# A change to a kernel

A Trainium2 kernel in Tile for eight cores. Each change is traced through the code before it is run; then its result is given, and at the end why.

## The inputs

From the reference program:

~~~python
kernel_name = 'mk_prb_d1_jaxref_r4_2d5e0e'
~~~

The reference program's inputs, by name, type and shape, before any split over the cores:

~~~text
L0_attn_x: bfloat16 [2, 2048, 512]
L0_attn_Wq: bfloat16 [16, 32, 32]
L0_attn_Wdkv: bfloat16 [16, 128, 32]
L0_attn_Wuk: bfloat16 [16, 128, 32]
L0_attn_Wuv: bfloat16 [16, 128, 32]
L0_attn_ln_g: bfloat16 [16, 128]
L0_attn_ln_b: bfloat16 [16, 128]
L0_attn_Wo_h: bfloat16 [16, 32, 32]
L0_attn_Wo: bfloat16 [512, 512]
L0_attn_bo: bfloat16 [512]
L0_ffn_gate_w: bfloat16 [512, 8]
L0_ffn_gate_b: bfloat16 [8]
L0_ffn_expert_w: bfloat16 [8, 512, 512]
L0_ffn_expert_b: bfloat16 [8, 512]
~~~

## The kernel

This version passes the check below.

~~~python
import math
import concourse.bass as bass
from concourse import mybir
F32 = mybir.dt.float32
BF = mybir.dt.bfloat16
AF = mybir.ActivationFunctionType
ALU = mybir.AluOpType
AX = mybir.AxisListType
ET = mybir.EngineType
RG = [list(range(8))]
EPS = 1e-5
def input_shard_spec():
    hd = ("core_a", "core_b")
    return {
        "L0_attn_x": ("hbm", None, None),
        "L0_attn_Wq": (hd, None, None),
        "L0_attn_Wdkv": (hd, None, None),
        "L0_attn_Wuk": (hd, None, None),
        "L0_attn_Wuv": (hd, None, None),
        "L0_attn_ln_g": (hd, None),
        "L0_attn_ln_b": (hd, None),
        "L0_attn_Wo_h": (hd, None, None),
    }
def kernel(tc, ins, outs):
    from contextlib import ExitStack
    with ExitStack() as ctx:
        _body(ctx, tc, ins, outs)
def _body(ctx, tc, ins, outs):
    nc = tc.nc
    x = ins["L0_attn_x"]
    out = outs[0]
    const = ctx.enter_context(tc.sbuf_pool(name="const", bufs=1))
    work = ctx.enter_context(tc.sbuf_pool(name="work", bufs=3))
    pp = ctx.enter_context(tc.sbuf_pool(name="pp", bufs=8))
    ps_sc = ctx.enter_context(tc.psum_pool(name="ps_sc", bufs=3))
    ps_acc = ctx.enter_context(tc.psum_pool(name="ps_acc", bufs=1))
    ps_f = ctx.enter_context(tc.psum_pool(name="ps_f", bufs=1))
    xb = [const.tile([128, 4, 512], BF, name=f"xb{c}") for c in range(4)]
    def load_xb(c, eng=None, n0=0, n1=4):
        (eng or nc.sync).dma_start(
            out=xb[c][:, n0:n1, :],
            in_=x[0, 512 * c + 128 * n0 : 512 * c + 128 * n1, :].rearrange("(n p) d -> p n d", p=128),
        )
    def wload(name, pat, shape, eng=None):
        t = const.tile(shape, BF, name=name)
        (eng or nc.sync).dma_start(out=t[:], in_=pat)
        return t
    load_xb(0, nc.sync, 0, 2)
    pid = nc.partition_id()
    bsel = pid % 2
    gsel = pid // 2
    xo_all = const.tile([128, 4, 512], BF, name="xo_all")
    nc.scalar.dma_start(
        out=xo_all[:].rearrange("p c (o d) -> p c o d", o=1),
        in_=x[0, :, :].rearrange("(c g p) d -> p c g d", c=4, p=128)[:, :, bass.ds(gsel, 1), :],
    )
    nc.scalar.preload_act_table_set("natural_log_exp_and_others")
    wd = wload("wd", ins["L0_attn_Wdkv"][:, :, :].rearrange("h l d -> l h d"), [128, 4, 32])
    g4 = wload("g4", ins["L0_attn_ln_g"][:, :], [4, 128])
    load_xb(0, nc.sync, 2, 4)
    wuk = wload("wuk", ins["L0_attn_Wuk"][:, :, :].rearrange("h l d -> l h d"), [128, 4, 32])
    wq = wload("wq", ins["L0_attn_Wq"][:, :, :].rearrange("h i j -> (h i) j"), [128, 32])
    wuv = wload("wuv", ins["L0_attn_Wuv"][:, :, :].rearrange("h l d -> l h d"), [128, 4, 32])
    woh = wload("woh", ins["L0_attn_Wo_h"][:, :, :].rearrange("h i j -> (h i) j"), [128, 32])
    b4 = wload("b4", ins["L0_attn_ln_b"][:, :], [4, 128])
    load_xb(1)
    bo = wload("bo", ins["L0_attn_bo"][:].partition_broadcast(128), [128, 512])
    gw = wload("gw", ins["L0_ffn_gate_w"][:, :].rearrange("(k p) e -> p k e", p=128), [128, 4, 8])
    gb = wload("gb", ins["L0_ffn_gate_b"][:].partition_broadcast(128), [128, 8])
    we = [None] * 8
    be = [None] * 8
    ew = ins["L0_ffn_expert_w"]
    def load_we(e):
        we[e] = wload(f"we{e}", ew[e, :, :].rearrange("(k p) o -> p k o", p=128), [128, 4, 512])
        be[e] = wload(f"be{e}", ins["L0_ffn_expert_b"][e, :].partition_broadcast(128), [128, 512])
    load_we(0)
    def bulk_loads():
        nonlocal wo
        gate = const.tile([128, 24], F32, name="bulk_gate")
        nc.sync.dma_start(out=gate[:], in_=mr[:].rearrange("p n k -> p (n k)"))
        load_we(1)
        load_we(2)
        load_xb(2)
        load_we(3)
        load_we(4)
        wo = wload("wo", ins["L0_attn_Wo"][:, :].rearrange("(n p) f -> p n f", p=128), [128, 4, 512])
        load_we(5)
        load_we(6)
        load_xb(3)
        load_we(7)
    wo = None
    ctx.enter_context(tc.manual_schedule(engines={ET.PE, ET.Activation, ET.DVE, ET.Pool, ET.SP}))
    ident = const.tile([128, 128], BF, name="ident")
    nc.gpsimd.memset(ident[:], 0.0)
    nc.gpsimd.affine_select(
        out=ident[:], in_=ident[:], compare_op=ALU.not_equal, fill=1.0, base=0,
        pattern=[[-1, 128]], channel_multiplier=1,
    )
    epst = const.tile([128, 1], F32, name="epst")
    nc.vector.memset(epst[:], EPS)
    bm = const.tile([128, 128], BF, name="bm")
    nc.vector.memset(bm[:], 0.0)
    bm4 = const.tile([128, 4], BF, name="bm4")
    nc.vector.memset(bm4[:], 0.0)
    for h in range(4):
        nc.vector.memset(bm[32 * h : 32 * h + 32, 32 * h : 32 * h + 32], 1.0)
        nc.vector.memset(bm4[32 * h : 32 * h + 32, h : h + 1], 1.0)
    ones = const.tile([128, 128], BF, name="ones")
    nc.vector.memset(ones[:], 1.0)
    cen = const.tile([128, 128], BF, name="cen")
    nc.vector.tensor_scalar(cen[:], ident[:], 1.0, -1.0 / 128, ALU.mult, ALU.add)
    xnT = const.tile([128, 2048], BF, name="xnT")
    kT = const.tile([128, 2048], BF, name="kT")
    qT = const.tile([128, 2048], BF, name="qT")
    V = const.tile([128, 16, 4, 33], BF, name="V")
    mv = const.tile([128, 4, 2], F32, name="mv")
    rr = const.tile([128, 4], F32, name="rr")
    rl = const.tile([128, 4], F32, name="rl")
    mvo = const.tile([128, 3, 2], F32, name="mvo")
    rlo = const.tile([128, 3], F32, name="rlo")
    mro = const.tile([128, 3, 2], F32, name="mro")
    mre = const.tile([128, 8, 6], F32, name="mre")
    mr = const.tile([128, 12, 2], F32, name="mr")
    xn = const.tile([128, 16, 128], BF, name="xn")
    kk = const.tile([128, 16, 4, 32], BF, name="kk")
    pr = const.tile([128, 2048], BF, name="pr")
    snd = [const.tile([128, 8, 128], BF, name=f"snd{e}") for e in range(4)]
    rcv = [const.tile([128, 8, 128], BF, name=f"rcv{e}") for e in range(4)]
    res = [const.tile([128, 512], BF, name=f"res{e}") for e in range(4)]
    evr = [const.tile([128, 8, 512], BF, name=f"evr{e}") for e in range(4)]
    def scratch():
        return ps_sc.tile([128, 2, 512], F32, name="sc", tag="sc")
    def sF():
        return ps_f.tile([128, 512], F32, name="ft", tag="ft")[:]
    def sA():
        return ps_acc.tile([128, 512], F32, name="acc", tag="acc")[:]
    def sS():
        return scratch()[:, 0, :]
    def st_stats(n):
        st = work.tile([128, 6], F32, name="st")
        nc.vector.bn_stats(st[:], xb[n // 4][:, n % 4, :])
        nc.vector.bn_aggr(mv[:, n, :], st[:])
    def st_rsq(n0, n1):
        nc.scalar.activation(rl[:, n0:n1], mv[:, n0:n1, 1], AF.Ln, bias=epst[:])
        nc.scalar.activation(rr[:, n0:n1], rl[:, n0:n1], AF.Exp, scale=-0.5)
    def so_stats(c):
        st = work.tile([128, 6], F32, name="st")
        nc.vector.bn_stats(st[:], xo_all[:, c, :])
        nc.vector.bn_aggr(mvo[:, c - 1, :], st[:])
    def so_rsq():
        nc.vector.tensor_copy(mro[:, :, 0], mvo[:, :, 0])
        nc.scalar.activation(rlo[:], mvo[:, :, 1], AF.Ln, bias=epst[:])
        nc.scalar.activation(mro[:, :, 1], rlo[:], AF.Exp, scale=-0.5)
    def so_gather():
        with tc.collective(replica_groups=RG, shared_outs=[mre[:]], sems=1) as cc:
            (sem,) = cc.sems
            inc = cc.remote_dma_broadcast_einops(
                mre[:], mro[:].rearrange("p c k -> p (c k)"), remote_sem=sem, repeat="R p f -> S p R f"
            )
            cc.wait_inc(sem, inc, acquire=[mre[:]])
    def so_pick():
        nc.vector.tensor_copy(
            mr[:].rearrange("p (c g) k -> p g c k", c=3),
            mre[:].rearrange("p (g b) (c k) -> p g b c k", b=2, c=3)[:, :, bass.ds(bsel, 1), :, :].rearrange(
                "p g b c k -> p g (b c) k"
            ),
        )
    def st_xn(n0, n1, eng=None):
        for n in range(n0, n1):
            m_, r_ = (mv[:, n, 0:1], rr[:, n : n + 1]) if n < 4 else (mr[:, n - 4, 0:1], mr[:, n - 4, 1:2])
            (eng or nc.vector).tensor_scalar(
                xn[:, n, :], xb[n // 4][:, n % 4, bass.ds(gsel * 128, 128)], m_, r_,
                ALU.subtract, ALU.mult,
            )
    def st_B(n0, n1, bank, cp=None):
        t = bank.bitcast(BF)
        for n in range(n0, n1):
            nc.tensor.transpose(t[:, 128 * (n - n0) : 128 * (n - n0) + 128], xn[:, n, :], ident[:])
        return lambda: (cp or nc.vector.tensor_copy)(xnT[:, 128 * n0 : 128 * n1], t[:, 0 : 128 * (n1 - n0)])
    def st_C1(n0, n1, bank):
        cs = slice(128 * n0, 128 * n1)
        t = bank[:, 0 : 128 * (n1 - n0)]
        nc.tensor.matmul(t, Gb[:], xnT[:, cs], start=True, stop=True)
        return lambda: nc.vector.tensor_tensor(pr[:, cs], t, xnT[:, cs], ALU.mult)
    def st_C2(n0, n1, bank, cp=None):
        cs = slice(128 * n0, 128 * n1)
        t = bank[:, 0 : 128 * (n1 - n0)]
        nc.tensor.matmul(t, Qb[:], xnT[:, cs], start=True, stop=True)
        return lambda: (cp or nc.vector.tensor_copy)(qT[:, cs], t)
    vcs = {}
    def st_D(n0, n1, bank):
        m = 4 * (n1 - n0)
        for n in range(n0, n1):
            nc.tensor.matmul(
                bank[:, 4 * (n - n0) : 4 * (n - n0) + 4], pr[:, 128 * n : 128 * n + 128], bm4[:],
                start=True, stop=True,
            )
        def post():
            vc = work.tile([128, 16], F32, name="vc")
            nc.vector.tensor_scalar(vc[:, 0:m], bank[:, 0:m], 0.0, EPS, ALU.max, ALU.add)
            vcs[n0] = vc
        return post
    rks = {}
    def st_rk(n0, n1):
        m = 4 * (n1 - n0)
        vl = work.tile([128, 16], F32, name="vl")
        rk = work.tile([128, 16], F32, name="rk")
        nc.scalar.activation(vl[:, 0:m], vcs[n0][:, 0:m], AF.Ln)
        nc.scalar.activation(rk[:, 0:m], vl[:, 0:m], AF.Exp, scale=-0.5)
        rks[n0] = rk
    def st_kk(n0, n1, eng):
        m = 4 * (n1 - n0)
        eng.tensor_tensor(
            kk[:, n0:n1, :, :].rearrange("p n h d -> p (n h) d"),
            xn[:, n0:n1, :].rearrange("p n (h d) -> p (n h) d", h=4),
            rks[n0][:, 0:m].unsqueeze(2).broadcast_to([128, m, 32]), ALU.mult,
        )
    def st_E(n0, n1, bank, cp=None):
        t = bank.bitcast(BF)
        for n in range(n0, n1):
            nc.tensor.transpose(
                t[:, 128 * (n - n0) : 128 * (n - n0) + 128],
                kk[:, n, :, :].rearrange("p h d -> p (h d)"), ident[:],
            )
        return lambda: (cp or nc.vector.tensor_copy)(kT[:, 128 * n0 : 128 * n1], t[:, 0 : 128 * (n1 - n0)])
    def st_F(n0, n1, bank, cp=None):
        m = n1 - n0
        for n in range(n0, n1):
            nc.tensor.matmul(
                bank[:, 128 * (n - n0) : 128 * (n - n0) + 128], kT[:, 128 * n : 128 * n + 128], Nb[:],
                start=True, stop=True,
            )
        return lambda: (cp or nc.vector.tensor_copy)(
            V[:, n0:n1, :, 0:32], bank[:, 0 : 128 * m].rearrange("p (n h e) -> p n h e", n=m, h=4)
        )
    def scores(u, j, sa, sb):
        for i in range(2):
            kt = 2 * j + i
            q0 = 256 * u + (128 if (j == u and i == 1) else 0)
            n = 256 * (u + 1) - q0
            for h in range(4):
                hs = slice(32 * h, 32 * h + 32)
                nc.tensor.matmul(
                    (sa, sb)[h // 2][:, h % 2, 256 * i : 256 * i + n],
                    kT[hs, 128 * kt : 128 * kt + 128], qT[hs, q0 : q0 + n],
                    start=True, stop=True, tile_position=(32 * h, 0),
                )
    def exps(u, j, sa, sb, mid=None):
        W = 512 if j < u else 384
        P = []
        for s_ in (sa, sb):
            if mid and s_ is sb:
                mid()
            t = pp.tile([128, 2, 512], BF, name="P", tag="P")
            nc.scalar.activation(t[:, :, 0:W], s_[:, :, 0:W], AF.Exp)
            P.append(t)
        if j == u:
            for t in P:
                v = t[:].rearrange("p h (i c) -> p h i c", i=2)[:, :, :, 0:128]
                nc.gpsimd.affine_select(
                    out=v, in_=v, pattern=[[0, 2], [0, 2], [1, 128]], compare_op=ALU.is_ge, fill=0.0,
                    base=0, channel_multiplier=-1,
                )
        return P
    groups = [(u, j) for u in range(8) for j in [u] + list(range(u))]
    G = len(groups)
    SA = {}
    SB = {}
    P = {}
    own = {}
    S8 = const.tile([128, 8], F32, name="S8")
    def gate_sum(bank):
        for k in range(4):
            nc.tensor.matmul(bank[:, 0:8], ones[:], gw[:, k, :], start=(k == 0), stop=(k == 3))
        return lambda: nc.vector.tensor_copy(S8[:], bank[:, 0:8])
    def own_x(c):
        xo = xo_all[:, c, :]
        acc = const.tile([128, 512], F32, name=f"facc{c}")
        nc.gpsimd.tensor_tensor(acc[:], xo, bo[:], ALU.add)
        own[c] = dict(xo=xo, acc=acc)
    def own_n(c):
        if c == 0:
            mo = const.tile([128, 2], F32, name="mo0")
            nc.vector.tensor_copy(mo[:, 0:1], mv[:, :, 0][:, bass.ds(gsel, 1)])
            nc.vector.tensor_copy(mo[:, 1:2], rr[:, bass.ds(gsel, 1)])
            mo = mo[:]
        else:
            mo = mro[:, c - 1, :]
        xno = const.tile([128, 512], BF, name=f"xno{c}")
        nc.vector.tensor_scalar(xno[:], own[c]["xo"], mo[:, 0:1], mo[:, 1:2], ALU.subtract, ALU.mult)
        own[c].update(mo=mo, xno=xno[:])
    def own_T(c, key, bank, cp=None):
        t = bank.bitcast(BF)
        for k in range(4):
            nc.tensor.transpose(t[:, 128 * k : 128 * k + 128], own[c][key][:, 128 * k : 128 * k + 128], ident[:])
        d = const.tile([128, 512], BF, name=f"{key}T{c}")
        own[c][key + "T"] = d
        return lambda: (cp or nc.vector.tensor_copy)(d[:], t[:, 0:512])
    def own_gate(c, bank):
        rT, mo = own[c]["xoT"], own[c]["mo"]
        for k in range(4):
            nc.tensor.matmul(
                bank[:, 0:8], rT[:, 128 * k : 128 * k + 128], gw[:, k, :], start=(k == 0), stop=(k == 3)
            )
        lg = work.tile([128, 8], F32, name="lg")
        own[c]["lg"] = lg
        return lambda: nc.vector.scalar_tensor_tensor(
            lg[:], S8[:], mo[:, 0:1], bank[:, 0:8], ALU.mult, ALU.subtract
        )
    def own_top2(c):
        lg, mo = own[c]["lg"], own[c]["mo"]
        nr = work.tile([128, 1], F32, name="nr")
        nc.vector.tensor_scalar(nr[:], mo[:, 1:2], -1.0, None, ALU.mult)
        lg2 = work.tile([128, 8], F32, name="lg2")
        nc.vector.scalar_tensor_tensor(lg2[:], lg[:], nr[:], gb[:], ALU.mult, ALU.add)
        m8 = work.tile([128, 8], F32, name="m8")
        nc.vector.max(m8[:], lg2[:])
        w = const.tile([128, 8], F32, name=f"w{c}")
        nc.vector.tensor_scalar(w[:], lg2[:], m8[:, 1:2], 0.5, ALU.is_ge, ALU.mult)
        own[c]["w"] = w
    ft = {}
    def ffn_mm(c, e, ks):
        if 0 in ks:
            ft[(c, e)] = sF()
        t = ft[(c, e)]
        xT = own[c]["xnoT"]
        for k in ks:
            nc.tensor.matmul(t, xT[:, 128 * k : 128 * k + 128], we[e][:, k, :], start=(k == 0), stop=(k == 3))
    def ffn_post(c, e):
        t = ft.pop((c, e))
        acc = own[c]["acc"]
        z = work.tile([128, 512], BF, name="z")
        nc.vector.tensor_tensor(z[:], t, be[e][:], ALU.add)
        y = work.tile([128, 512], BF, name="y")
        nc.vector.tensor_scalar(y[:], z[:], 0.0, own[c]["w"][:, e : e + 1], ALU.max, ALU.mult)
        nc.gpsimd.tensor_tensor(acc[:], acc[:], y[:], ALU.add)
    woT = const.tile([128, 4, 512], BF, name="woT")
    def prep_wo(k, bank):
        t = bank.bitcast(BF)
        for n in range(4):
            nc.tensor.transpose(t[:, 128 * n : 128 * n + 128], wo[:, n, 128 * k : 128 * k + 128], ident[:])
        return lambda: nc.vector.tensor_copy(woT[:, k, :], t[:, 0:512])
    def pv(u, j, P_, acc, first):
        for i in range(2):
            kt = 2 * j + i
            for h in range(4):
                for qb in range(2):
                    if j == u and i == 1:
                        if qb == 0:
                            continue
                        c0 = 256
                    else:
                        c0 = 256 * i + 128 * qb
                    nc.tensor.matmul(
                        acc[:, qb, h, :], P_[h // 2][:, h % 2, c0 : c0 + 128], V[:, kt, h, :],
                        start=(first and i == 0 and h == 0 and qb == 0), stop=(j == u - 1 or u == 0),
                        skip_group_check=True,
                    )
    fo = {}
    def finish_dve(u, acc):
        rd = work.tile([128, 8], F32, name="rd")
        av = acc.rearrange("p b h e -> p (b h) e")
        nc.vector.reciprocal(rd[:], av[:, :, 32])
        o = work.tile([128, 8, 32], BF, name="o")
        nc.vector.tensor_tensor(
            o[:], av[:, :, 0:32], rd[:].unsqueeze(2).broadcast_to([128, 8, 32]), ALU.mult
        )
        fo[u] = o
    def finish_T(u, bank):
        t = bank.bitcast(BF)
        of = fo[u][:].rearrange("p (b h) e -> p b (h e)", b=2)
        for b in range(2):
            nc.tensor.transpose(t[:, 128 * b : 128 * b + 128], of[:, b, :], ident[:])
        h = 2 * (u % 2)
        return lambda: nc.vector.tensor_scalar(
            snd[u // 2][:].rearrange("p (g b) q -> p g b q", b=2)[:, h : h + 2, bass.ds(bsel, 1), :],
            t[:, 0:256].rearrange("p (g b q) -> p g b q", g=2, b=1),
            cvT[:], None, ALU.add,
        )
    def exchange(e):
        with tc.collective(replica_groups=RG, shared_outs=[rcv[e][:]], sems=1) as cc:
            (sem,) = cc.sems
            inc = cc.remote_dma_broadcast_einops(
                rcv[e][:], snd[e][:].rearrange("p s q -> p (s q)"), remote_sem=sem,
                rearrange="R p (S q) -> S p R q",
            )
            cc.wait_inc(sem, inc, acquire=[rcv[e][:]])
    def outproj(e, bank):
        rv = rcv[e][:].rearrange("p (g b) q -> p g b q", b=2)
        for g in range(4):
            nc.tensor.matmul(
                bank, rv[:, g, bass.ds(bsel, 1), :].rearrange("p b q -> p (b q)"), woT[:, g, :],
                start=(g == 0), stop=(g == 3),
            )
        return lambda: nc.vector.tensor_tensor(res[e][:], bank, own[e]["acc"][:], ALU.add)
    def gather(e):
        with tc.collective(replica_groups=RG, shared_outs=[evr[e][:]], sems=1) as cc:
            (sem,) = cc.sems
            inc = cc.remote_dma_broadcast_einops(
                evr[e][:], res[e][:], remote_sem=sem, repeat="R p f -> S p R f"
            )
            cc.wait_inc(sem, inc, acquire=[evr[e][:]])
        for b in range(2):
            nc.sync.dma_start(
                out=out[b, 512 * e : 512 * e + 512, :].rearrange("(g q) d -> q g d", q=128),
                in_=evr[e][:].rearrange("p (g b) d -> p g b d", b=2)[:, :, b, :],
            )
    nc.gpsimd.memset(V[:, :, :, 32:33], 1.0)
    for e in range(4):
        nc.gpsimd.memset(snd[e][:], 0.0)
    st_stats(0)
    st_stats(1)
    st_rsq(0, 2)
    p = sF()
    nc.tensor.matmul(p[:, 0:128], cen[:], wd[:].rearrange("p h d -> p (h d)"), start=True, stop=True)
    wc = const.tile([128, 128], BF, name="wc")
    nc.scalar.copy(wc[:], p[:, 0:128])
    p2 = sA()
    nc.tensor.matmul(p2[:, 0:4], g4[:], ident[0:4, 0:4], start=True, stop=True)
    gbT = const.tile([128, 8], BF, name="gbT")
    nc.scalar.copy(gbT[:, 0:4], p2[:, 0:4])
    st_xn(0, 2)
    def masked(bank, lhsT, rhs, name, scale=1.0):
        nc.tensor.matmul(bank[:, 0:128], lhsT, rhs, start=True, stop=True)
        t = const.tile([128, 128], BF, name=name)
        nc.vector.scalar_tensor_tensor(t[:], bank[:, 0:128], scale, bm[:], ALU.mult, ALU.mult)
        return t
    def blk(src, name):
        t = const.tile([128, 4, 32], BF, name=name)
        nc.gpsimd.tensor_tensor(
            t[:], src[:].unsqueeze(1).broadcast_to([128, 4, 32]),
            bm[:].rearrange("p (h d) -> p h d", h=4), ALU.mult,
        )
        return t[:].rearrange("p h d -> p (h d)")
    def transp(bank, src, name):
        qb = bank.bitcast(BF)
        nc.tensor.transpose(qb[:, 0:128], src, ident[:])
        t = const.tile([128, 128], BF, name=name)
        nc.scalar.copy(t[:], qb[:, 0:128])
        return t
    wq_b = blk(wq, "wq_b")
    woh_b = blk(woh, "woh_b")
    Gb = masked(sS(), wc[:], wc[:], "Gb", 1.0 / 128)
    b = st_B(0, 2, sS(), nc.scalar.copy)
    wcg = const.tile([128, 4, 32], BF, name="wcg")
    nc.vector.tensor_tensor(
        wcg[:], wc[:].rearrange("p (h d) -> p h d", h=4),
        gbT[:, 0:4].unsqueeze(2).broadcast_to([128, 4, 32]), ALU.mult,
    )
    wcgf = wcg[:].rearrange("p h d -> p (h d)")
    b()
    st_stats(2)
    wqT = transp(sS(), wq_b, "wqT")
    T1 = masked(sA(), wuk[:].rearrange("p h d -> p (h d)"), wcgf, "T1")
    b = st_C1(0, 2, sF())
    b()
    st_stats(3)
    q = sS()
    nc.tensor.matmul(q[:, 0:128], wqT[:], T1[:], start=True, stop=True)
    Qb = const.tile([128, 128], BF, name="Qb")
    nc.scalar.mul(Qb[:], q[:, 0:128], 1.0 / math.sqrt(128.0))
    b = st_D(0, 2, sS())
    b()
    st_rk(0, 2)
    b = st_C2(0, 2, sS(), nc.scalar.copy)
    b()
    st_rsq(2, 4)
    so_stats(1)
    st_kk(0, 2, nc.vector)
    b = st_E(0, 2, sF())
    st_xn(2, 4)
    b()
    so_stats(2)
    SA[0] = scratch()
    SB[0] = scratch()
    scores(*groups[0], SA[0], SB[0])
    so_stats(3)
    def mid0():
        so_rsq()
        so_gather()
    P[0] = exps(*groups[0], SA[0], SB[0], mid0)
    b = st_B(2, 4, sA())
    b()
    T2 = masked(sF(), wuv[:].rearrange("p h d -> p (h d)"), wcgf, "T2")
    b = st_C1(2, 4, sS())
    b()
    b = st_C2(2, 4, sA())
    b()
    b = st_D(2, 4, sF())
    b()
    st_rk(2, 4)
    wohT = transp(sS(), woh_b, "wohT")
    own_x(0)
    own_n(0)
    st_kk(2, 4, nc.vector)
    b = st_E(2, 4, sA())
    b()
    so_pick()
    bulk_loads()
    st_xn(4, 8)
    q = sF()
    nc.tensor.matmul(q[:, 0:128], T2[:], wohT[:], start=True, stop=True)
    nc.tensor.matmul(q[:, 128:132], b4[:], ident[0:4, 0:4], start=True, stop=True)
    Nb = const.tile([128, 128], BF, name="Nb")
    nc.vector.tensor_copy(Nb[:], q[:, 0:128])
    nc.vector.tensor_copy(gbT[:, 4:8], q[:, 128:132])
    cvT = const.tile([128, 1], F32, name="cvT")
    bwb = const.tile([128, 1], BF, name="bwb")
    def bias_col1(bank):
        nc.tensor.matmul(bank[:, 0:4], wuv[:].rearrange("p h d -> p (h d)"), gbT[:, 4:8], start=True, stop=True)
        def post():
            bws = const.tile([128, 4], F32, name="bws")
            nc.vector.tensor_tensor(bws[:], bank[:, 0:4], bm4[:], ALU.mult)
            bw1 = const.tile([128, 1], F32, name="bw1")
            nc.vector.reduce_sum(bw1[:], bws[:], axis=AX.X)
            nc.vector.tensor_copy(bwb[:], bw1[:])
        return post
    def bias_col2(bank):
        nc.tensor.matmul(bank[:, 0:1], wohT[:], bwb[:], start=True, stop=True)
        return lambda: nc.vector.tensor_copy(cvT[:], bank[:, 0:1])
    ex = {g: [] for g in range(G + 2)}
    pre = {g: [] for g in range(G + 2)}
    dv = {g: [] for g in range(G + 2)}
    ac = {g: [] for g in range(G + 2)}
    po = {g: [] for g in range(G + 2)}
    rx = {0: [], 1: [], 2: []}
    ap_ = {g: [] for g in range(G + 2)}
    rx[0] += [lambda k: st_B(4, 8, k), lambda k: st_F(0, 4, k)]
    ex[0] += [lambda k: st_C1(4, 8, k), lambda k: st_C2(4, 8, k)]
    rx[1] += [lambda k: st_E(4, 8, k), bias_col1]
    ap_[1] += [lambda: st_rk(4, 8)]
    pre[1] += [lambda: st_kk(4, 8, nc.vector)]
    ex[1] += [lambda k: own_T(0, "xno", k), lambda k: own_T(0, "xo", k)]
    rx[2] += [bias_col2, lambda k: st_F(4, 8, k), gate_sum, lambda k: own_gate(0, k)]
    dv[2] += [lambda: own_top2(0)]
    dv[2] += [lambda: st_xn(8, 12)]
    ex[4] += [lambda k: st_B(8, 12, k)]
    ex[5] += [lambda k: st_C1(8, 12, k)]
    ex[6] += [lambda k: st_C2(8, 12, k)]
    ex[7] += [lambda k: st_D(8, 12, k)]
    ap_[8] += [lambda: st_rk(8, 12)]
    pre[8] += [lambda: st_kk(8, 12, nc.vector)]
    ex[8] += [lambda k: st_E(8, 12, k)]
    ex[9] += [lambda k: st_F(8, 12, k)]
    pre[2] += [lambda: own_x(1)]
    dv[2] += [lambda: own_n(1)]
    ex[3] += [lambda k: own_T(1, "xno", k)]
    ex[5] += [lambda k: own_T(1, "xo", k)]
    ex[6] += [lambda k: own_gate(1, k)]
    dv[6] += [lambda: own_top2(1)]
    for k_ in range(4):
        ex[(10, 11, 12, 12)[k_]] += [lambda k, k_=k_: prep_wo(k_, k)]
    dv[13] += [lambda: st_xn(12, 14)]
    dv[14] += [lambda: st_xn(14, 16)]
    ex[16] += [lambda k: st_B(12, 16, k)]
    ex[17] += [lambda k: st_C1(12, 16, k)]
    ex[18] += [lambda k: st_C2(12, 16, k), lambda k: st_D(12, 16, k)]
    ap_[19] += [lambda: st_rk(12, 16)]
    pre[19] += [lambda: st_kk(12, 16, nc.vector)]
    ex[19] += [lambda k: st_E(12, 16, k)]
    ex[20] += [lambda k: st_F(12, 16, k)]
    pre[9] += [lambda: own_x(2)]
    dv[9] += [lambda: own_n(2)]
    ex[13] += [lambda k: own_T(2, "xno", k)]
    ex[14] += [lambda k: own_T(2, "xo", k)]
    ex[15] += [lambda k: own_gate(2, k)]
    dv[15] += [lambda: own_top2(2)]
    pre[21] += [lambda: own_x(3)]
    dv[21] += [lambda: own_n(3)]
    ex[23] += [lambda k: own_T(3, "xno", k)]
    ex[24] += [lambda k: own_T(3, "xo", k)]
    ex[25] += [lambda k: own_gate(3, k)]
    dv[25] += [lambda: own_top2(3)]
    ends = {}
    for g, (u, j) in enumerate(groups):
        ends[u] = g
    for u in range(7):
        ex[ends[u] + 2] = [lambda k, u=u: finish_T(u, k)] + ex[ends[u] + 2]
        if u % 2 == 1:
            po[ends[u] + 2] += [lambda u=u: exchange(u // 2)]
    for e, s_ in ((0, 15), (1, 21), (2, 30)):
        ex[s_] += [lambda k, e=e: outproj(e, k)]
        po[s_] += [lambda e=e: gather(e)]
    F0 = 3
    blocks = [(c, e) for c in range(4) for e in range(8)]
    acc = {}
    def do_pv(g):
        u, j = groups[g]
        first = j == u
        if first:
            acc[u] = sA()[:, 0:264].rearrange("p (b h e) -> p b h e", b=2, h=4)
        pv(u, j, P.pop(g), acc[u], first)
        if g == ends[u]:
            finish_dve(u, acc[u])
    def extras(g, x_):
        assert len(ex[g]) <= 2, (g, len(ex[g]))
        posts = [f(x_[:, i, :]) for i, f in enumerate(ex[g])]
        for f in posts:
            f()
    def rounds(fs):
        for f in fs:
            f(sF())()
    SA[1] = scratch()
    for g in range(G):
        if g + 1 < G:
            SB[g + 1] = scratch()
            scores(*groups[g + 1], SA[g + 1], SB[g + 1])
            for f in ap_[g]:
                f()
            P[g + 1] = exps(*groups[g + 1], SA[g + 1], SB[g + 1])
        for f in pre[g]:
            f()
        if g < F0:
            rounds(rx[g])
        if g >= 1:
            do_pv(g - 1)
        if g + 2 < G:
            SA[g + 2] = scratch()
        if ex[g]:
            extras(g, SA[g + 2] if g + 2 < G else scratch())
        if g == 0:
            rounds([lambda k: st_D(4, 8, k)])
        blkc = blocks[g - F0] if 0 <= g - F0 < len(blocks) else None
        if blkc:
            ffn_mm(*blkc, (0, 1, 2, 3))
            ffn_post(*blkc)
        for f in dv[g] + ac[g] + po[g]:
            f()
    do_pv(G - 1)
    x_ = scratch()
    finish_T(7, x_[:, 0, :])()
    exchange(3)
    x_ = scratch()
    outproj(3, x_[:, 0, :])()
    gather(3)
~~~

## The check

Each version is built for the chip and then run in the instruction-level simulator with its race detector on. The run must end, and the outputs must be finite and agree with the reference within bounds. A version can fail by a data race, a semaphore race, a deadlock, NaN or inf, wrong values, a read of memory that it has not written, or a refusal by the build. The simulator fills memory that was never written with NaN and refuses most reads of bytes that still belong to an earlier tile. Tile gives a tile its slot at its first write; tiles of one tag take their slots in the order in which the code first writes them, while other ready work may be reordered; a deadlock over slots is found when the kernel is built.

## Change 1, to the kernel above

~~~diff
--- before.py
+++ after.py
@@ -9,6 +9,8 @@
 ET = mybir.EngineType
 RG = [list(range(8))]
 EPS = 1e-5
+NB = 15
+I32 = mybir.dt.uint32
 def input_shard_spec():
     hd = ("core_a", "core_b")
     return {
@@ -67,28 +69,18 @@
     bo = wload("bo", ins["L0_attn_bo"][:].partition_broadcast(128), [128, 512])
     gw = wload("gw", ins["L0_ffn_gate_w"][:, :].rearrange("(k p) e -> p k e", p=128), [128, 4, 8])
     gb = wload("gb", ins["L0_ffn_gate_b"][:].partition_broadcast(128), [128, 8])
-    we = [None] * 8
-    be = [None] * 8
     ew = ins["L0_ffn_expert_w"]
-    def load_we(e):
-        we[e] = wload(f"we{e}", ew[e, :, :].rearrange("(k p) o -> p k o", p=128), [128, 4, 512])
-        be[e] = wload(f"be{e}", ins["L0_ffn_expert_b"][e, :].partition_broadcast(128), [128, 512])
-    load_we(0)
+    eb_in = ins["L0_ffn_expert_b"]
+    wo = wload("wo", ins["L0_attn_Wo"][:, :].rearrange("(n p) f -> p n f", p=128), [128, 4, 512])
+    wst = ctx.enter_context(tc.sbuf_pool(name="wst", bufs=4))
+    dram = ctx.enter_context(tc.tile_pool(name="dram", bufs=1, space=bass.MemoryType.DRAM))
+    XN = dram.tile([512, 512], BF, name="XN")
+    Y = dram.tile([128 * NB, 512], BF, name="Y")
     def bulk_loads():
-        nonlocal wo
         gate = const.tile([128, 24], F32, name="bulk_gate")
         nc.sync.dma_start(out=gate[:], in_=mr[:].rearrange("p n k -> p (n k)"))
-        load_we(1)
-        load_we(2)
         load_xb(2)
-        load_we(3)
-        load_we(4)
-        wo = wload("wo", ins["L0_attn_Wo"][:, :].rearrange("(n p) f -> p n f", p=128), [128, 4, 512])
-        load_we(5)
-        load_we(6)
         load_xb(3)
-        load_we(7)
-    wo = None
     ctx.enter_context(tc.manual_schedule(engines={ET.PE, ET.Activation, ET.DVE, ET.Pool, ET.SP}))
     ident = const.tile([128, 128], BF, name="ident")
     nc.gpsimd.memset(ident[:], 0.0)
@@ -109,6 +101,29 @@
     nc.vector.memset(ones[:], 1.0)
     cen = const.tile([128, 128], BF, name="cen")
     nc.vector.tensor_scalar(cen[:], ident[:], 1.0, -1.0 / 128, ALU.mult, ALU.add)
+    rev8 = const.tile([128, 8], F32, name="rev8")
+    thr = const.tile([128, 4], F32, name="thr")
+    blkid = const.tile([128, NB], F32, name="blkid")
+    io128 = const.tile([128, 128], F32, name="io128")
+    pcol = const.tile([128, 1], F32, name="pcol")
+    ccol = const.tile([128, 8], F32, name="ccol")
+    lowe = const.tile([128, 8, 8], F32, name="lowe")
+    tri = const.tile([128, 128], BF, name="tri")
+    def routing_consts():
+        def io(t, pattern, base=0, cm=0):
+            nc.gpsimd.iota(t, pattern, base=base, channel_multiplier=cm, allow_small_or_imprecise_dtypes=True)
+        io(rev8[:], [[-1, 8]], base=8)
+        io(thr[:], [[128, 4]])
+        io(blkid[:], [[1, NB]])
+        io(io128[:], [[1, 128]])
+        io(pcol[:], [[0, 1]], cm=1)
+        io(ccol[:].rearrange("p (k c) -> p k c", k=2), [[0, 2], [1, 4]])
+        io(lowe[:], [[1, 8], [-1, 8]])
+        nc.gpsimd.tensor_scalar(lowe[:], lowe[:], 0.0, None, ALU.is_gt)
+        nc.gpsimd.affine_select(
+            out=tri[:], in_=ones[:], compare_op=ALU.is_gt, fill=0.0, base=0, pattern=[[1, 128]],
+            channel_multiplier=-1,
+        )
     xnT = const.tile([128, 2048], BF, name="xnT")
     kT = const.tile([128, 2048], BF, name="kT")
     qT = const.tile([128, 2048], BF, name="qT")
@@ -119,6 +134,7 @@
     mvo = const.tile([128, 3, 2], F32, name="mvo")
     rlo = const.tile([128, 3], F32, name="rlo")
     mro = const.tile([128, 3, 2], F32, name="mro")
+    mo4 = const.tile([128, 4, 2], F32, name="mo4")
     mre = const.tile([128, 8, 6], F32, name="mre")
     mr = const.tile([128, 12, 2], F32, name="mr")
     xn = const.tile([128, 16, 128], BF, name="xn")
@@ -127,7 +143,8 @@
     snd = [const.tile([128, 8, 128], BF, name=f"snd{e}") for e in range(4)]
     rcv = [const.tile([128, 8, 128], BF, name=f"rcv{e}") for e in range(4)]
     res = [const.tile([128, 512], BF, name=f"res{e}") for e in range(4)]
-    evr = [const.tile([128, 8, 512], BF, name=f"evr{e}") for e in range(4)]
+    evp = ctx.enter_context(tc.sbuf_pool(name="evp", bufs=2))
+    evr = {}
     def scratch():
         return ps_sc.tile([128, 2, 512], F32, name="sc", tag="sc")
     def sF():
@@ -267,73 +284,178 @@
     SA = {}
     SB = {}
     P = {}
-    own = {}
+    fbase = const.tile([128, 4, 512], F32, name="fbase")
+    xnr = const.tile([128, 4, 512], BF, name="xnr")
+    xoT = const.tile([128, 4, 512], BF, name="xoT")
     S8 = const.tile([128, 8], F32, name="S8")
-    def gate_sum(bank):
-        for k in range(4):
-            nc.tensor.matmul(bank[:, 0:8], ones[:], gw[:, k, :], start=(k == 0), stop=(k == 3))
-        return lambda: nc.vector.tensor_copy(S8[:], bank[:, 0:8])
-    def own_x(c):
-        xo = xo_all[:, c, :]
-        acc = const.tile([128, 512], F32, name=f"facc{c}")
-        nc.gpsimd.tensor_tensor(acc[:], xo, bo[:], ALU.add)
-        own[c] = dict(xo=xo, acc=acc)
-    def own_n(c):
-        if c == 0:
-            mo = const.tile([128, 2], F32, name="mo0")
-            nc.vector.tensor_copy(mo[:, 0:1], mv[:, :, 0][:, bass.ds(gsel, 1)])
-            nc.vector.tensor_copy(mo[:, 1:2], rr[:, bass.ds(gsel, 1)])
-            mo = mo[:]
-        else:
-            mo = mro[:, c - 1, :]
-        xno = const.tile([128, 512], BF, name=f"xno{c}")
-        nc.vector.tensor_scalar(xno[:], own[c]["xo"], mo[:, 0:1], mo[:, 1:2], ALU.subtract, ALU.mult)
-        own[c].update(mo=mo, xno=xno[:])
-    def own_T(c, key, bank, cp=None):
+    lg = const.tile([128, 4, 8], F32, name="lg")
+    oh = const.tile([128, 2, 4, 8], F32, name="oh")
+    Mb = const.tile([128, 4, 8], BF, name="Mb")
+    Mc = const.tile([128, 5, 8], BF, name="Mc")
+    slot = const.tile([128, 8], F32, name="slot")
+    slot_i = const.tile([128, 8], I32, name="slot_i")
+    tok_i = const.tile([128, NB], I32, name="tok_i")
+    eb_i = const.tile([128, NB], mybir.dt.int32, name="eb_i")
+    rh = const.tile([128, 8, 2, NB], BF, name="rh")
+    ohl = const.tile([128, 8, 128], BF, name="ohl")
+    def own_stats():
+        nc.vector.tensor_copy(mo4[:, 0, 0:1], mv[:, :, 0][:, bass.ds(gsel, 1)])
+        nc.vector.tensor_copy(mo4[:, 0, 1:2], rr[:, bass.ds(gsel, 1)])
+        nc.vector.tensor_copy(mo4[:, 1:4, :], mro[:])
+    def own_base(c):
+        nc.gpsimd.tensor_tensor(fbase[:, c, :], xo_all[:, c, :], bo[:], ALU.add)
+    def own_norm(c):
+        nc.vector.tensor_scalar(
+            xnr[:, c, :], xo_all[:, c, :], mo4[:, c, 0:1], mo4[:, c, 1:2], ALU.subtract, ALU.mult
+        )
+    def own_store():
+        nc.sync.dma_start(out=XN[:, :].rearrange("(c p) d -> p c d", p=128), in_=xnr[:])
+    def own_T(c, bank, cp=None):
         t = bank.bitcast(BF)
         for k in range(4):
-            nc.tensor.transpose(t[:, 128 * k : 128 * k + 128], own[c][key][:, 128 * k : 128 * k + 128], ident[:])
-        d = const.tile([128, 512], BF, name=f"{key}T{c}")
-        own[c][key + "T"] = d
-        return lambda: (cp or nc.vector.tensor_copy)(d[:], t[:, 0:512])
-    def own_gate(c, bank):
-        rT, mo = own[c]["xoT"], own[c]["mo"]
+            nc.tensor.transpose(t[:, 128 * k : 128 * k + 128], xo_all[:, c, 128 * k : 128 * k + 128], ident[:])
+        return lambda: (cp or nc.vector.tensor_copy)(xoT[:, c, :], t[:, 0:512])
+    def gate_mm(bank):
+        for k in range(4):
+            nc.tensor.matmul(bank[:, 32:40], ones[:], gw[:, k, :], start=(k == 0), stop=(k == 3))
+        for c in range(4):
+            for k in range(4):
+                nc.tensor.matmul(
+                    bank[:, 8 * c : 8 * c + 8], xoT[:, c, 128 * k : 128 * k + 128], gw[:, k, :],
+                    start=(k == 0), stop=(k == 3),
+                )
+        def post():
+            tt = nc.vector.tensor_tensor
+            mu = mo4[:, :, 0:1].broadcast_to([128, 4, 8])
+            nc.vector.tensor_copy(S8[:], bank[:, 32:40])
+            t0 = work.tile([128, 4, 8], F32, name="rt0")
+            tt(t0[:], S8[:].unsqueeze(1).broadcast_to([128, 4, 8]), mu, ALU.mult)
+            tt(lg[:], bank[:, 0:32].rearrange("p (c e) -> p c e", c=4), t0[:], ALU.subtract)
+        return post
+    def bcl(ap, n):
+        return ap.unsqueeze(2).broadcast_to([ap.shape[0], ap.shape[1], n])
+    rev_b = rev8[:].unsqueeze(1).broadcast_to([128, 4, 8])
+    def route_top(k):
+        tt = nc.vector.tensor_tensor
+        if k == 0:
+            tt(lg[:], lg[:], mo4[:, :, 1:2].broadcast_to([128, 4, 8]), ALU.mult)
+            tt(lg[:], lg[:], gb[:].unsqueeze(1).broadcast_to([128, 4, 8]), ALU.add)
+        else:
+            nc.vector.scalar_tensor_tensor(lg[:], oh[:, 0], -1e30, lg[:], ALU.mult, ALU.add)
+        m = work.tile([128, 4], F32, name="rm")
+        nc.vector.reduce_max(m[:], lg[:], axis=AX.X)
+        q = work.tile([128, 4, 8], F32, name="rq")
+        tt(q[:], lg[:], bcl(m[:], 8), ALU.is_equal)
+        tt(q[:], q[:], rev_b, ALU.mult)
+        i_ = work.tile([128, 4], F32, name="ri")
+        nc.vector.reduce_max(i_[:], q[:], axis=AX.X)
+        tt(oh[:, k], rev_b, bcl(i_[:], 8), ALU.is_equal)
+        if k == 1:
+            tt(Mb[:], oh[:, 0], oh[:, 1], ALU.add)
+            nc.vector.memset(Mc[:, 0, :], 0.0)
+            for c in range(4):
+                tt(Mc[:, c + 1, :], Mc[:, c, :], Mb[:, c, :], ALU.add)
+    def rank_mm(bank):
+        R = bank[:, 0:32]
+        nc.tensor.matmul(R, tri[:], Mb[:].rearrange("p c e -> p (c e)"), start=True, stop=False)
+        nc.tensor.matmul(R, ones[:], Mc[:, 0:4, :].rearrange("p c e -> p (c e)"), start=False, stop=True)
+        nc.tensor.matmul(bank[:, 32:40], ones[:], Mc[:, 4, :], start=True, stop=True)
+        def post():
+            tt = nc.vector.tensor_tensor
+            q = work.tile([128, 8, 4], F32, name="rc")
+            tt(q[:], bcl(bank[:, 32:40], 4), thr[:].unsqueeze(1).broadcast_to([128, 8, 4]), ALU.is_gt)
+            nb = work.tile([128, 8], F32, name="rnb")
+            nc.vector.reduce_sum(nb[:], q[:], axis=AX.X)
+            up = work.tile([128, 8, 8], F32, name="rup")
+            tt(up[:], lowe[:], nb[:].unsqueeze(1).broadcast_to([128, 8, 8]), ALU.mult)
+            cx = work.tile([128, 8], F32, name="rcx")
+            nc.vector.reduce_sum(cx[:], up[:], axis=AX.X)
+            sf = work.tile([128, 4, 8], F32, name="rsf")
+            nc.vector.scalar_tensor_tensor(
+                sf[:], cx[:].unsqueeze(1).broadcast_to([128, 4, 8]), 128.0, R.rearrange("p (c e) -> p c e", c=4),
+                ALU.mult, ALU.add,
+            )
+            for k in range(2):
+                t = work.tile([128, 4, 8], F32, name="rst")
+                tt(t[:], oh[:, k], sf[:], ALU.mult)
+                nc.vector.reduce_sum(slot[:, 4 * k : 4 * k + 4], t[:], axis=AX.X)
+            tt(nb[:], nb[:], cx[:], ALU.add)
+            eq = work.tile([128, NB, 8], F32, name="req")
+            tt(eq[:], bcl(blkid[:], 8), nb[:].unsqueeze(1).broadcast_to([128, NB, 8]), ALU.is_ge)
+            ebf = work.tile([128, NB], F32, name="rebf")
+            nc.vector.reduce_sum(ebf[:], eq[:], axis=AX.X)
+            nc.vector.tensor_scalar(eb_i[:], ebf[:], 7.0, None, ALU.min)
+            nc.vector.tensor_copy(slot_i[:], slot[:])
+        return post
+    def route_inv():
+        tt = nc.vector.tensor_tensor
+        hi_i = work.tile([128, 8], I32, name="rhi")
+        nc.vector.tensor_scalar(hi_i[:], slot_i[:], 7, None, ALU.logical_shift_right)
+        hi = work.tile([128, 8], F32, name="rhf")
+        nc.vector.tensor_copy(hi[:], hi_i[:])
+        lo = work.tile([128, 8], F32, name="rlo_")
+        nc.vector.scalar_tensor_tensor(lo[:], hi[:], -128.0, slot[:], ALU.mult, ALU.add)
+        tt(ohl[:], bcl(lo[:], 128), io128[:].unsqueeze(1).broadcast_to([128, 8, 128]), ALU.is_equal)
+        oq = work.tile([128, 8, NB], F32, name="roq")
+        tt(oq[:], bcl(hi[:], NB), blkid[:].unsqueeze(1).broadcast_to([128, 8, NB]), ALU.is_equal)
+        nc.vector.tensor_scalar(rh[:, :, 0, :], oq[:], pcol[:], None, ALU.mult)
+        tt(rh[:, :, 1, :], oq[:], bcl(ccol[:], NB), ALU.mult)
+    def inv_mm(bank):
+        for k in range(8):
+            nc.tensor.matmul(
+                bank[:, 0 : 2 * NB], ohl[:, k, :], rh[:, k, :, :].rearrange("p a b -> p (a b)"),
+                start=(k == 0), stop=(k == 7),
+            )
+        def post():
+            t1 = work.tile([128, NB], F32, name="rt1")
+            nc.vector.tensor_copy(t1[:], bank[:, 0:NB])
+            nc.vector.scalar_tensor_tensor(tok_i[:], bank[:, NB : 2 * NB], 128.0, t1[:], ALU.mult, ALU.add)
+        return post
+    we, be, xg, xgT, ft = {}, {}, {}, {}, {}
+    def blk_load(i):
+        e_ = nc.sync.value_load(eb_i[0:1, i : i + 1], min_val=0, max_val=7)
+        we[i] = wst.tile([128, 4, 512], BF, name="we", tag="we")
+        nc.sync.dma_start(
+            out=we[i][:].rearrange("p (x k) o -> p x k o", x=1),
+            in_=ew[bass.ds(e_, 1), :, :].rearrange("e (k p) o -> p e k o", p=128),
+        )
+        be[i] = wst.tile([128, 512], BF, name="be", tag="be")
+        nc.sync.dma_start(
+            out=be[i][:], in_=eb_in[bass.ds(e_, 1), :].rearrange("e o -> (e o)").partition_broadcast(128)
+        )
+    def blk_gather(i):
+        xg[i] = wst.tile([128, 512], BF, name="xg", tag="xg")
+        nc.gpsimd.indirect_dma_start(
+            xg[i][:], None, XN[:, :], bass.IndirectOffsetOnAxis(ap=tok_i[:, i : i + 1], axis=0)
+        )
+    def blk_T(i, bank):
+        t = bank.bitcast(BF)
+        for k in range(4):
+            nc.tensor.transpose(t[:, 128 * k : 128 * k + 128], xg[i][:, 128 * k : 128 * k + 128], ident[:])
+        xgT[i] = wst.tile([128, 512], BF, name="xgT", tag="xgT")
+        return lambda: nc.vector.tensor_copy(xgT[i][:], t[:, 0:512])
+    def blk_mm(i):
+        ft[i] = sF()
         for k in range(4):
             nc.tensor.matmul(
-                bank[:, 0:8], rT[:, 128 * k : 128 * k + 128], gw[:, k, :], start=(k == 0), stop=(k == 3)
-            )
-        lg = work.tile([128, 8], F32, name="lg")
-        own[c]["lg"] = lg
-        return lambda: nc.vector.scalar_tensor_tensor(
-            lg[:], S8[:], mo[:, 0:1], bank[:, 0:8], ALU.mult, ALU.subtract
-        )
-    def own_top2(c):
-        lg, mo = own[c]["lg"], own[c]["mo"]
-        nr = work.tile([128, 1], F32, name="nr")
-        nc.vector.tensor_scalar(nr[:], mo[:, 1:2], -1.0, None, ALU.mult)
-        lg2 = work.tile([128, 8], F32, name="lg2")
-        nc.vector.scalar_tensor_tensor(lg2[:], lg[:], nr[:], gb[:], ALU.mult, ALU.add)
-        m8 = work.tile([128, 8], F32, name="m8")
-        nc.vector.max(m8[:], lg2[:])
-        w = const.tile([128, 8], F32, name=f"w{c}")
-        nc.vector.tensor_scalar(w[:], lg2[:], m8[:, 1:2], 0.5, ALU.is_ge, ALU.mult)
-        own[c]["w"] = w
-    ft = {}
-    def ffn_mm(c, e, ks):
-        if 0 in ks:
-            ft[(c, e)] = sF()
-        t = ft[(c, e)]
-        xT = own[c]["xnoT"]
-        for k in ks:
-            nc.tensor.matmul(t, xT[:, 128 * k : 128 * k + 128], we[e][:, k, :], start=(k == 0), stop=(k == 3))
-    def ffn_post(c, e):
-        t = ft.pop((c, e))
-        acc = own[c]["acc"]
+                ft[i], xgT[i][:, 128 * k : 128 * k + 128], we[i][:, k, :], start=(k == 0), stop=(k == 3)
+            )
+    def blk_post(i):
         z = work.tile([128, 512], BF, name="z")
-        nc.vector.tensor_tensor(z[:], t, be[e][:], ALU.add)
+        nc.vector.tensor_tensor(z[:], ft.pop(i), be[i][:], ALU.add)
         y = work.tile([128, 512], BF, name="y")
-        nc.vector.tensor_scalar(y[:], z[:], 0.0, own[c]["w"][:, e : e + 1], ALU.max, ALU.mult)
-        nc.gpsimd.tensor_tensor(acc[:], acc[:], y[:], ALU.add)
+        nc.vector.tensor_scalar(y[:], z[:], 0.0, None, ALU.max)
+        nc.sync.dma_start(out=Y[128 * i : 128 * i + 128, :], in_=y[:])
+    yg = const.tile([128, 8, 512], BF, name="yg")
+    def comb_gather(c):
+        for k in range(2):
+            nc.gpsimd.indirect_dma_start(
+                yg[:, 4 * k + c, :], None, Y[:, :], bass.IndirectOffsetOnAxis(ap=slot_i[:, 4 * k + c : 4 * k + c + 1], axis=0)
+            )
+    def comb_add(c):
+        t = work.tile([128, 512], F32, name="ysum")
+        nc.vector.tensor_tensor(t[:], yg[:, c, :], yg[:, 4 + c, :], ALU.add)
+        nc.vector.scalar_tensor_tensor(fbase[:, c, :], t[:], 0.5, fbase[:, c, :], ALU.mult, ALU.add)
     woT = const.tile([128, 4, 512], BF, name="woT")
     def prep_wo(k, bank):
         t = bank.bitcast(BF)
@@ -392,8 +514,9 @@
                 bank, rv[:, g, bass.ds(bsel, 1), :].rearrange("p b q -> p (b q)"), woT[:, g, :],
                 start=(g == 0), stop=(g == 3),
             )
-        return lambda: nc.vector.tensor_tensor(res[e][:], bank, own[e]["acc"][:], ALU.add)
+        return lambda: nc.vector.tensor_tensor(res[e][:], bank, fbase[:, e, :], ALU.add)
     def gather(e):
+        evr[e] = evp.tile([128, 8, 512], BF, name="evr", tag="evr")
         with tc.collective(replica_groups=RG, shared_outs=[evr[e][:]], sems=1) as cc:
             (sem,) = cc.sems
             inc = cc.remote_dma_broadcast_einops(
@@ -490,8 +613,7 @@
     b()
     st_rk(2, 4)
     wohT = transp(sS(), woh_b, "wohT")
-    own_x(0)
-    own_n(0)
+    own_stats()
     st_kk(2, 4, nc.vector)
     b = st_E(2, 4, sA())
     b()
@@ -523,54 +645,53 @@
     dv = {g: [] for g in range(G + 2)}
     ac = {g: [] for g in range(G + 2)}
     po = {g: [] for g in range(G + 2)}
-    rx = {0: [], 1: [], 2: []}
+    rx = {g: [] for g in range(G)}
     ap_ = {g: [] for g in range(G + 2)}
     rx[0] += [lambda k: st_B(4, 8, k), lambda k: st_F(0, 4, k)]
+    pre[0] += [routing_consts]
     ex[0] += [lambda k: st_C1(4, 8, k), lambda k: st_C2(4, 8, k)]
     rx[1] += [lambda k: st_E(4, 8, k), bias_col1]
     ap_[1] += [lambda: st_rk(4, 8)]
     pre[1] += [lambda: st_kk(4, 8, nc.vector)]
-    ex[1] += [lambda k: own_T(0, "xno", k), lambda k: own_T(0, "xo", k)]
-    rx[2] += [bias_col2, lambda k: st_F(4, 8, k), gate_sum, lambda k: own_gate(0, k)]
-    dv[2] += [lambda: own_top2(0)]
-    dv[2] += [lambda: st_xn(8, 12)]
-    ex[4] += [lambda k: st_B(8, 12, k)]
-    ex[5] += [lambda k: st_C1(8, 12, k)]
-    ex[6] += [lambda k: st_C2(8, 12, k)]
+    ex[1] += [lambda k: own_T(0, k), lambda k: own_T(1, k)]
+    ex[2] += [lambda k: own_T(2, k)]
+    rx[2] += [bias_col2, lambda k: st_F(4, 8, k), lambda k: own_T(3, k), gate_mm]
+    dv[2] += [lambda: route_top(0), lambda: own_norm(0), lambda: own_norm(1)]
+    dv[3] += [lambda: route_top(1), lambda: own_norm(2), lambda: own_norm(3), own_store]
+    ex[4] += [rank_mm]
+    dv[4] += [route_inv, lambda: st_xn(8, 12)]
+    rx[5] += [inv_mm]
+    ex[5] += [lambda k: st_B(8, 12, k)]
+    ex[6] += [lambda k: st_C1(8, 12, k), lambda k: st_C2(8, 12, k)]
     ex[7] += [lambda k: st_D(8, 12, k)]
     ap_[8] += [lambda: st_rk(8, 12)]
     pre[8] += [lambda: st_kk(8, 12, nc.vector)]
     ex[8] += [lambda k: st_E(8, 12, k)]
     ex[9] += [lambda k: st_F(8, 12, k)]
-    pre[2] += [lambda: own_x(1)]
-    dv[2] += [lambda: own_n(1)]
-    ex[3] += [lambda k: own_T(1, "xno", k)]
-    ex[5] += [lambda k: own_T(1, "xo", k)]
-    ex[6] += [lambda k: own_gate(1, k)]
-    dv[6] += [lambda: own_top2(1)]
     for k_ in range(4):
-        ex[(10, 11, 12, 12)[k_]] += [lambda k, k_=k_: prep_wo(k_, k)]
-    dv[13] += [lambda: st_xn(12, 14)]
-    dv[14] += [lambda: st_xn(14, 16)]
-    ex[16] += [lambda k: st_B(12, 16, k)]
-    ex[17] += [lambda k: st_C1(12, 16, k)]
-    ex[18] += [lambda k: st_C2(12, 16, k), lambda k: st_D(12, 16, k)]
+        ex[(3, 26, 27, 27)[k_]] += [lambda k, k_=k_: prep_wo(k_, k)]
+    dv[12] += [lambda: st_xn(12, 14)]
+    dv[13] += [lambda: st_xn(14, 16)]
+    ex[14] += [lambda k: st_B(12, 16, k)]
+    ex[15] += [lambda k: st_C1(12, 16, k)]
+    ex[17] += [lambda k: st_C2(12, 16, k)]
+    ex[18] += [lambda k: st_D(12, 16, k)]
     ap_[19] += [lambda: st_rk(12, 16)]
     pre[19] += [lambda: st_kk(12, 16, nc.vector)]
     ex[19] += [lambda k: st_E(12, 16, k)]
     ex[20] += [lambda k: st_F(12, 16, k)]
-    pre[9] += [lambda: own_x(2)]
-    dv[9] += [lambda: own_n(2)]
-    ex[13] += [lambda k: own_T(2, "xno", k)]
-    ex[14] += [lambda k: own_T(2, "xo", k)]
-    ex[15] += [lambda k: own_gate(2, k)]
-    dv[15] += [lambda: own_top2(2)]
-    pre[21] += [lambda: own_x(3)]
-    dv[21] += [lambda: own_n(3)]
-    ex[23] += [lambda k: own_T(3, "xno", k)]
-    ex[24] += [lambda k: own_T(3, "xo", k)]
-    ex[25] += [lambda k: own_gate(3, k)]
-    dv[25] += [lambda: own_top2(3)]
+    for c in range(4):
+        pre[10 + c] += [lambda c=c: own_base(c)]
+    fblk = {11 + i: i for i in range(NB)}
+    for g, i in fblk.items():
+        po[g - 4] += [lambda i=i: blk_load(i), lambda i=i: blk_gather(i)]
+        ex[g - 1] += [lambda k, i=i: blk_T(i, k)]
+    po[26] += [lambda: comb_gather(0), lambda: comb_gather(1)]
+    po[27] += [lambda: comb_gather(2), lambda: comb_gather(3)]
+    dv[28] += [lambda: comb_add(0)]
+    dv[29] += [lambda: comb_add(1)]
+    dv[30] += [lambda: comb_add(2)]
+    dv[31] += [lambda: comb_add(3)]
     ends = {}
     for g, (u, j) in enumerate(groups):
         ends[u] = g
@@ -578,11 +699,9 @@
         ex[ends[u] + 2] = [lambda k, u=u: finish_T(u, k)] + ex[ends[u] + 2]
         if u % 2 == 1:
             po[ends[u] + 2] += [lambda u=u: exchange(u // 2)]
-    for e, s_ in ((0, 15), (1, 21), (2, 30)):
+    for e, s_ in ((0, 29), (1, 31), (2, 33)):
         ex[s_] += [lambda k, e=e: outproj(e, k)]
         po[s_] += [lambda e=e: gather(e)]
-    F0 = 3
-    blocks = [(c, e) for c in range(4) for e in range(8)]
     acc = {}
     def do_pv(g):
         u, j = groups[g]
@@ -593,7 +712,7 @@
         if g == ends[u]:
             finish_dve(u, acc[u])
     def extras(g, x_):
-        assert len(ex[g]) <= 2, (g, len(ex[g]))
+        assert len(ex[g]) <= 2 or g + 2 >= G, (g, len(ex[g]))
         posts = [f(x_[:, i, :]) for i, f in enumerate(ex[g])]
         for f in posts:
             f()
@@ -610,8 +729,7 @@
             P[g + 1] = exps(*groups[g + 1], SA[g + 1], SB[g + 1])
         for f in pre[g]:
             f()
-        if g < F0:
-            rounds(rx[g])
+        rounds(rx[g])
         if g >= 1:
             do_pv(g - 1)
         if g + 2 < G:
@@ -620,10 +738,9 @@
             extras(g, SA[g + 2] if g + 2 < G else scratch())
         if g == 0:
             rounds([lambda k: st_D(4, 8, k)])
-        blkc = blocks[g - F0] if 0 <= g - F0 < len(blocks) else None
-        if blkc:
-            ffn_mm(*blkc, (0, 1, 2, 3))
-            ffn_post(*blkc)
+        if g in fblk:
+            blk_mm(fblk[g])
+            blk_post(fblk[g])
         for f in dv[g] + ac[g] + po[g]:
             f()
     do_pv(G - 1)
~~~

### Trace

1. The diff in order.
- `NB = 15` and `I32` (uint32) are added.
- `we`/`be` const tiles give way to pool `wst` (4 buffers). DRAM tiles `XN` [512,512] and `Y` [1920,512] appear. `wo` loads early.
- `routing_consts` fills `rev8`, `thr`, `blkid`, `io128`, `pcol`, `ccol`, `lowe`, `tri` on gpsimd.
- `mo4` is added. `evr` moves to pool `evp` (2 buffers).
- `own_*` become `own_stats`, `own_base`, `own_norm`, `own_store`, `own_T`, using `fbase`, `xnr` and `xoT` [128,4,512].
- Gate and routing become `gate_mm`, `route_top`, `rank_mm`, `route_inv`, `inv_mm`.
- The FFN becomes `blk_load`, `blk_gather`, `blk_T`, `blk_mm`, `blk_post`, then `comb_gather` and `comb_add`.
- `outproj` adds `fbase`. The schedule tables are rewritten, `rounds(rx[g])` runs for every g, and the `extras` assert is relaxed.

2. Does space shrink? Removed per partition: `we` 32 KiB, `be` 8, `facc` 8, `xno` 4, two transposed sets 8, `evr` 32. Added: `wst` 28 KiB, `fbase` 8, `xnr` 4, `xoT` 4, `yg` 8, `evp` 16, `ohl` 2, and some small work tags with `ysum` 6. The sum goes down. PSUM pools are unchanged at 6+1+1 banks.

3. Can 15 blocks hold every assignment? There are 512 tokens times two, 1024 in all. The sum of ceil(n_e/128) over eight experts is at most 8+7 = 15. The last slot is below 1920, the row count of `Y`. `NB` holds.

4. Does the extras assert hold? `groups` has 36 entries; `ends` is 0,2,5,9,14,20,27,35, so `finish_T` lands at 2,4,7,11,16,22,29. Counts: ex[2] = finish_T(0), own_T(2): 2. ex[4] = finish_T(1), rank_mm: 2. ex[7] = finish_T(2), st_D: 2. ex[11] = finish_T(3), blk_T(1): 2. ex[14], [15], [17], [18], [19], [20] each pair a K/V stage with blk_T. ex[16] and ex[22] pair finish_T with blk_T. ex[27] has two prep_wo, ex[29] has finish_T(6) and outproj(0). None exceeds 2.

5. Do the `wst` slots cycle? Block i loads at po[7+i] and is used at g = 11+i. Block 4 loads at po[11]; block 0's `blk_mm` and `blk_post` stand earlier in the body of g = 11. Block 14 loads at po[21], where block 10 has just been consumed. The reused slot's reader precedes its writer in code, so no slot cycle forms.

6. Are the routing operands written first? `routing_consts` runs at pre[0]; `rev8` is first read at dv[2], `thr` and `lowe` at ex[4], `pcol` and `ccol` at dv[4]. `mo4` is filled by `own_stats` from `mv`, `rr` and `mro`, all written earlier in code. `Mb` and `Mc` come from dv[3] before ex[4]. All of these close.

7. Is the gate input complete? `gate_mm` reads, for c in 0..3, `xoT[:, c, 128 * k : 128 * k + 128]`. The only writer is the post of `own_T`, `(cp or nc.vector.tensor_copy)(xoT[:, c, :], t[:, 0:512])`. The placements are:
- ex[1]: own_T(0), own_T(1)
- ex[2]: own_T(2)
- rx[2]: `[bias_col2, lambda k: st_F(4, 8, k), lambda k: own_T(3, k), gate_mm]`

The loop body runs `for f in pre[g]: f()`, then `rounds(rx[g])`, then `do_pv(g - 1)`, then `extras(...)`.

8. By hand at g = 1: rx[1] runs st_E and bias_col1; extras then write xoT slices 0 and 1. At g = 2: rounds run bias_col2, st_F, own_T(3), which writes slice 3 (bytes 3072 to 4095 of the row), then gate_mm. Its matmuls for c = 0 and 1 read written data. For c = 2 they read bytes 2048 to 3071, and nothing has written them. Only afterwards, in the extras of g = 2, does own_T(2) write them.

9. Could an order save this? A dependency follows code order: the read of slice 2 precedes its write, so the write is ordered after the read. PE and DVE are under `manual_schedule`, and PE matmuls complete in program order by the Trainium skill's tensor-engine page. `xoT` is a const tile of its own, and no memset or other name covers slice 2. The stationary operand of four matmuls is therefore unwritten memory on every schedule and every core.

10. What follows from it? The simulator's fill makes it NaN: `bank[:, 16:24]` would be NaN and so would `lg[:, 2, :]`. In `route_top`, a NaN compared with `is_equal` would give 0, so the output might even stay finite but misrouted. The origin is the read itself, met before any of that.

11. PSUM rules for the remaining accumulations: `gate_mm` closes each group before the next opens in the bank; `rank_mm` does its two-matmul group and then opens columns 32:40. A later start clears bits, not data, by the Trainium skill's PSUM page, so closed sums survive. `inv_mm` has one group of eight. Each vector op takes at most one PSUM tensor: `t0` is built in SBUF first, `t1` copies one half first. These close.

12. DRAM traffic: `own_store` writes `XN` at dv[3], and the first gather is at po[7]. Every `Y` block is written by g = 25, and `comb_gather` starts at po[26]. Both are Tile DRAM tiles and so are tracked. `fbase` gets its base at pre[10..13], comb_add at dv[28..31], and outproj(0) at ex[29], (1) at 31, (2) at 33. comb_add(1) at dv[29] precedes ex[31]; comb_add(2) at dv[30] precedes ex[33]. Ordered.

13. Legality: iota and affine_select touch SBUF on gpsimd only. Indirect DMAs are issued from gpsimd, where that page places them, with uint32 offsets. The reductions write F32. Nothing printed shows a build refusal; whether the builder objects to `value_load` or to the expert slice cannot be told from these lines.

14. Weighing: one fault is certain, the read of `xoT[:, 2, :]` in `gate_mm` at g = 2 before `own_T(2)` in the same trip's extras. NaN in the logits and wrong routing would be its consequences and would come later. The forecast is a failure by a read of never-written memory, with a NaN report the nearest alternative label.

Verdict before the run: it reads memory that it has not written, or goes out of bounds (chance of passing: 3 in 100).

### Result

The version read memory that it had not written, or went out of bounds.

~~~text
concourse.bass_interp.WorkerFailure: Worker process crashed during simulation: 1 (exit code 1), 2 (exit code 1), 3 (exit code 1), 4 (exit code 1), 6 (exit code 1), 7 (exit code 1), 8 (exit code 1)
Worker 1 raised RuntimeError: Attempt to read data for sbuf tensor xoT_224 (id: 66) accessed memory that's uninitialized
(The other workers' errors are in this exception's `raised`, and on stderr.)
~~~

## Trying a fix

Steps 7 and 8 found this: worker 1's read of uninitialized `xoT_224` is `gate_mm` reading `xoT[:, 2, :]` before the extras at g = 2 run `own_T(2)`. That transpose must precede `gate_mm`; placing it in `rx[2]` keeps the routing schedule.

~~~diff
--- before.py
+++ after.py
@@ -655,6 +655,5 @@
     pre[1] += [lambda: st_kk(4, 8, nc.vector)]
     ex[1] += [lambda k: own_T(0, k), lambda k: own_T(1, k)]
-    ex[2] += [lambda k: own_T(2, k)]
-    rx[2] += [bias_col2, lambda k: st_F(4, 8, k), lambda k: own_T(3, k), gate_mm]
+    rx[2] += [bias_col2, lambda k: st_F(4, 8, k), lambda k: own_T(2, k), lambda k: own_T(3, k), gate_mm]
     dv[2] += [lambda: route_top(0), lambda: own_norm(0), lambda: own_norm(1)]
     dv[3] += [lambda: route_top(1), lambda: own_norm(2), lambda: own_norm(3), own_store]
~~~

`rounds` runs each post before the next entry, so all four slices of `xoT` are written before `gate_mm`. The extra round takes the single `ft` bank in turn, and `ex[2]` keeps only `finish_T(0)`; no tile is added. The remaining risk is a hidden fault in code whose results the failed run never reached: the register-indexed expert loads, the indirect gathers, the rotating `evr` buffers, or wrong routing values. Their printed order and index arithmetic close, so a pass is more likely. Chance of passing: 77 in 100.

The patched version passed the check.

The patched version passed, so `own_T(2)` ahead of `gate_mm` suffices under the check; it was not run on a chip. The patch cures the fault, and the routing stages keep their trips. It gives up the placement of chunk 2's transposes after `do_pv(1)` in the extras: they now take one more turn of the single `ft` bank before it. That turn is one more `ft` tile from `sF()`, so the try's "no tile is added" holds for memory but not for the count of tiles. By the code, `rx[1]` would also be early enough.

## Why change 1 failed

The stated check lists a read of memory that the version has not written as a failure; Tile's dependencies follow code order, so a later write in the same trip cannot serve an earlier read.

The first kernel was protected by placement: `own_T(0, "xo", k)` in `ex[1]` came a trip before `own_gate(0, k)` in `rx[2]`.

A chip would be harmed by the code's own order: chunk 2's 128 tokens would get logits from stale SBUF bytes, which can misroute them and disturb the slots of others (not run).

The trace in hindsight. Step 8 decided it, on the loop order quoted in step 7, and step 9 rightly found no other writer of slice 2. In step 13, "that page" points back to the PSUM page's mention in step 11, where the DMA page is meant: it is the skill's DMA page that places indirect DMAs on gpsimd. The result settles step 10's question of which symptom comes first: the read itself, before any NaN is reported. Step 13 left open whether the builder objects to `value_load` or the expert slice; the failing version reached simulation and the patched version passed with both, so that doubt is closed. Step 10's account of NaN under `is_equal` is a guess that no run shows. The trace named no second fault, and the pass of the patched version shows none.

To carry over. When per-chunk work is merged into one step that reads all chunks of a shared tile, list each chunk's writer by trip and by its place inside the trip; a writer in the same trip's later phase comes too late.
